# A change to a kernel

A Trainium2 kernel in Tile. Each change is traced through the code before it is run; then its result is given, and at the end why.

## The inputs

From the reference program:

~~~python
kernel_name = 'mk_xattn_ffn_d1_seqx_r2_9b4629'
~~~

The reference program's inputs, by name, type and shape:

~~~text
x: float32 [8, 1024, 512]
ctx_768: float32 [8, 64, 384]
L0_xattn_Wq: float32 [512, 512]
L0_xattn_Wk: float32 [384, 512]
L0_xattn_Wv: float32 [384, 512]
L0_xattn_Wo: float32 [512, 512]
L0_xattn_bo: float32 [512]
L0_ffn_w_gate: float32 [2048, 512]
L0_ffn_w_up: float32 [2048, 512]
L0_ffn_w_down: float32 [512, 2048]
~~~

## The kernel

This version passes the check below. Parts that the changes do not touch are left out, as marked.

~~~python
from contextlib import ExitStack
import concourse.bass as bass
import concourse.tile as tile
from concourse import mybir
from concourse.bass import ts
from concourse.masks import make_identity
from concourse._compat import with_exitstack
F32 = mybir.dt.float32
BF16 = mybir.dt.bfloat16
U16 = mybir.dt.uint16
FP8 = mybir.dt.float8e4
AF = mybir.ActivationFunctionType
ALU = mybir.AluOpType
AX = mybir.AxisListType
PSUM = bass.MemoryType.PSUM
ET = mybir.EngineType
ALL = {ET.PE, ET.Activation, ET.DVE, ET.Pool, ET.SP}
P = 128
HEADS = 8
EPS = 1e-5
CLIP = 1e-5
MAGIC = 12582912.0
# ... lines 23 to 37 left out
):
    nc = tc.nc
    B, S, D = x.shape
    L, C = context.shape[1:]
    FF = w_gate.shape[0]
    ND = D // P
    NC = C // P
    NF = FF // P
    NS = FF // 512
    BL = B * L
    NT = S // P
    NQ = NT // 2
    NU = B * NT
    LEAD = 6
    HALF = FF // 2
    assert D == 512 and L * 2 == P and D == HEADS * 64 and BL == 512
    const = ctx.enter_context(tc.tile_pool(name="const", bufs=1))
    apool = ctx.enter_context(tc.tile_pool(name="apool", bufs=1))
    small = ctx.enter_context(tc.tile_pool(name="small", bufs=4))
    fpool = ctx.enter_context(tc.tile_pool(name="fpool", bufs=2))
    psum = ctx.enter_context(tc.tile_pool(name="psum", bufs=1, space=PSUM))
    ctx.enter_context(tc.manual_schedule(engines=ALL))
    rounds = {"product": [6, 7], "bank": [0, 1, 2, 3, 4, 5], "x": [6], "z": [7], "y": [7]}
    def next_bank(kind, name):
        n = rounds[kind].pop(0)
        rounds[kind].append(n)
        return psum.tile([P, 512], F32, tag=f"bank_{n}", name=name)
    def product(name):
        return next_bank("product", name)
    def bank(name):
        return next_bank("bank", name)
    def transposed(name):
        return bank(name).rearrange("p (n m) -> p n m", n=ND)
    ident = const.tile([P, P], F32, name="ident")
    make_identity(nc, ident)
    six = const.tile([P, 2, P], F32, name="p_sum_6")
    magic = const.tile([P, 1], F32, name="magic")
    nc.vector.memset(magic, MAGIC)
    minus_magic = const.tile([P, 1], F32, name="minus_magic")
    nc.vector.memset(minus_magic, -MAGIC)
    neg_half = const.tile([P, 1], F32, name="neg_half")
    nc.gpsimd.memset(neg_half, -0.5)
    wq_t = const.tile([P, ND, D], F32, name="wq_t")
    wo_sb = const.tile([P, ND, D], F32, name="wo_sb")
    bo_sb = const.tile([P, D], F32, name="bo_sb")
    k_t = const.tile([P, ND, BL], F32, name="k_t")
    v_t = const.tile([P, ND, BL], F32, name="v_t")
    wg_t = const.tile([P, NF, ND // 2, P], U16, name="wg_t")
    arena = const.tile([P, 2 * ND * FF], BF16, name="arena")
    wu_t = arena[:, : ND * FF // 2].bitcast(U16).rearrange("p (n c f) -> p n c f", n=NF, c=ND // 2)
    wd_t = arena[:, ND * FF // 2 :][:, : ND * FF // 2].bitcast(U16)
    wd_t = wd_t.rearrange("p (f d) -> p f d", f=NF // 2)
    sums_room = arena[:, ND * FF :].bitcast(F32).rearrange("p (i n) -> p i n", n=2 * P)
    p_sums = [sums_room[:, i].rearrange("p (c t) -> p c t", c=2) for i in range(4)] + [six]
    value_sums = [
        [sums_room[:, ts(2 + 3 * i + j, 2)] for j in range(3)] for i in range(2)
    ]
    def every_other(pairs, e):
        return pairs.bitcast(FP8).rearrange("p (m e) -> p e m", e=2)[:, e]
    def in_chunks(whole):
        return whole.rearrange("q (c p e) -> q c e p", p=P, e=2)
    def as_chunks(row):
        return row.rearrange("q (c e p) -> q c e p", p=P, e=2)
    score_rooms = [const.tile([P, ND, 512], F32, name=f"score_w_{i}") for i in range(3)]
    value_rooms = [const.tile([P, ND, D], F32, name=f"value_w_{i}") for i in range(3)]
    x_room = const.tile([P, 12 * D], F32, name="x_room")
    ones = x_room[:, 10 * D :][:, :P]
    nc.vector.memset(ones, 1.0)
    ln_room = const.tile([P, 4 * D], F32, name="ln_room")
    room = const.tile([P, 6 * D * 2], F32, name="room")
# ... lines 108 to 113 left out
    LATE = NU - 10
# ... lines 115 to 117 left out
    w_step = const.tile([P, 3], F32, name="w_step")
    w_scale = const.tile([P, 3], F32, name="w_scale")
    x_in = x.rearrange("b (p q r) d -> b q p r d", p=P, q=NQ)
    x_out = out.rearrange("b (p q r) d -> b q p r d", p=P, q=NQ)
    x_tiles = {}
    def load_x(pair):
        t = x_room[:, ts(pair % 6, 2 * D)].rearrange("p (r d) -> p r d", r=2)
        nc.sync.dma_start(out=t, in_=x_in[pair // NQ, pair % NQ])
        x_tiles[pair] = t
    def x_tile(i):
        return x_tiles[i // 2][:, i % 2, :]
    at = 0
    def early(*shape):
        nonlocal at
        n = 2 * shape[0] * shape[1]
        t = arena[:, at : at + n].bitcast(F32).rearrange("p (n d) -> p n d", n=shape[0])
        at += n
        return t
# ... lines 136 to 140 left out
    def transpose_context(c):
        held["context", c] = pt = transposed(f"ctx_tp_{c}")
        for k in range(NC):
            n, d = (0, k) if c == NC else (1 + k, c)
            nc.tensor.transpose(pt[:, k, :], ctx_sb[:, n, ts(d, P)], ident)
    def copy_context(c, copy):
        frm = held["context", c][:, :NC, :]
        if c == NC:
            copy(ctx_t[:, :, : 2 * L], frm)
        else:
            copy(ctx_t[:, c, 2 * L :], frm.rearrange("p n m -> p (n m)"))
    early_cols, late_cols = slice(0, 2 * L), slice(2 * L, BL)
    def project_context(w_sb, j, cols, name):
        pm = bank(f"{name}_{j}")[:, : cols.stop - cols.start]
        for c in range(NC):
            nc.tensor.matmul(
                pm, lhsT=w_sb[:, c, ts(j, P)], rhs=ctx_t[:, c, cols],
                start=(c == 0), stop=(c == NC - 1),
            )
        held[name, j] = pm
    def copy_projected(to, j, cols, name, copy):
        copy(to[:, j, cols], held[name, j])
    def transpose_wq(j):
        held["wq", j] = pt = transposed(f"wq_tp_{j}")
        for n in range(ND):
            nc.tensor.transpose(pt[:, n, :], wq_sb[:, n, ts(j, P)], ident)
    def centre_wq(j):
        row = held["wq", j].rearrange("p n m -> p (n m)")
        st = small.tile([P, 6], F32, tag="st", name=f"st_wq_{j}")
        nc.vector.bn_stats(st, row)
        mv = small.tile([P, 2], F32, tag="mv", name=f"mv_wq_{j}", bufs=8)
        nc.vector.bn_aggr(mv, st)
        nc.vector.tensor_scalar(wq_t[:, j, :], row, mv[:, 0:1], None, ALU.subtract)
    score_w, value_w = {}, {}
    held = {}
    def score_products(two, c):
        for b in (2 * two, 2 * two + 1):
            score_w[b] = score_rooms[b % 3]
        pm = [bank(f"score_ps_{two}_{c}_{h}") for h in range(2)]
        for j in range(ND):
            for h in range(2):
                rows = slice(64 * h, 64 * h + 64)
                nc.tensor.matmul(
                    pm[h][:, ts(j, P)], lhsT=wq_t[rows, j, ts(c, P)],
                    rhs=k_t[rows, j, ts(two, 2 * L)], start=True, stop=True,
                )
        held["score", c] = pm
    def score_copies(two, c, h, copy):
        frm = held["score", c][h].rearrange("p (j b l) -> p b j l", j=ND, b=2)
        for b in range(2):
            to = score_w[2 * two + b][:, c, :].rearrange("p (j h l) -> p h j l", j=ND, h=2)
            copy(to[:, h], frm[:, b])
    def value_products(two, j):
        for b in (2 * two, 2 * two + 1):
            value_w[b] = value_rooms[b % 3]
        pm = [bank(f"value_ps_{two}_{j}_{h}") for h in range(2)]
        for h in range(2):
            rows = slice(64 * h, 64 * h + 64)
            nc.tensor.matmul(
                pm[h], lhsT=v_t[rows, j, ts(two, 2 * L)], rhs=wo_sb[rows, j, :],
                start=True, stop=True,
            )
        held["value", j] = pm
    def value_copies(two, j, h, copy):
        for b in range(2):
            to = value_w[2 * two + b][64 * h : 64 * h + 64, j, :]
            frm = held["value", j][h][64 * b : 64 * b + 64, :]
            if j == 0 and h == 0:
                nc.vector.tensor_tensor(to, frm, bo_sb[64 * b : 64 * b + 64, :], ALU.add)
            else:
                copy(to, frm)
    def norm_stats(src, name, gain):
        mv = mean_var(src, name)
        return mv, inverse_std(mv, name, gain)
    def mean_var(src, name):
        st = small.tile([P, 6], F32, tag="st", name=f"st_{name}")
        nc.vector.bn_stats(st, src)
        mv = small.tile([P, 2], F32, tag="mv", name=f"mv_{name}", bufs=8)
        nc.vector.bn_aggr(mv, st)
        return mv
    def inverse_std(mv, name, gain):
        ve = small.tile([P, 1], F32, tag="ve", name=f"ve_{name}")
        nc.gpsimd.tensor_scalar(ve, mv[:, 1:2], EPS, gain, ALU.add, ALU.mult)
        rs = small.tile([P, 1], F32, tag="rs", name=f"rs_{name}", bufs=8)
        nc.gpsimd.tensor_tensor(rs, ve, neg_half, ALU.pow)
        return rs
    def act_scale(am, steps, name, dq=None):
        step = small.tile([P, 1], F32, tag="step", name=f"step_{name}")
        nc.vector.tensor_scalar(step, am, CLIP, 1.0 / 127.0, ALU.max, ALU.mult)
        scale = small.tile([P, 1], F32, tag="scale", name=f"scale_{name}")
        nc.vector.reciprocal(scale, step)
        if dq is None:
            dq = small.tile([P, 2], F32, tag="dq", name=f"dq_{name}")
        n = steps.shape[1]
        nc.vector.tensor_scalar(dq[:, :n], steps, step, None, ALU.mult)
        return scale, dq
    def split(src, name):
        halves = apool.tile([P, 2, D], U16, tag=f"{name[0]}2", name=f"split_{name}")
        nc.gpsimd.tensor_copy(halves, src.bitcast(U16).rearrange("p (d h) -> p h d", h=2))
        halves_t = apool.tile([P, 2 * ND, P], U16, tag=f"{name[0]}2_t", name=f"split_t_{name}")
        nc.sync.dma_start_transpose(out=halves_t, in_=halves.rearrange("p h d -> p (h d)"))
        return halves_t
    def join(copy, halves_t, name):
        whole = apool.tile(
            [P, ND, P], F32, tag=f"{name[0]}_t", name=f"{name[0]}_t_{name}", bufs=1 + (name[0] == "p")
        )
        copy(
            whole.rearrange("p c t -> p (c t)").bitcast(U16).rearrange("p (m h) -> p h m", h=2),
            halves_t.rearrange("p (h c) t -> p h (c t)", h=2),
        )
        return whole
    class Attention:
        def __init__(self, i):
            self.i, self.b, self.name = i, i // NT, f"a{i}"
        def transpose_x(self):
            self.x = x_tile(self.i)
            self.pt = transposed(f"x_tp_{self.name}")
            for c in range(ND):
                nc.tensor.transpose(self.pt[:, c, :], self.x[:, ts(c, P)], ident)
        def copy_x(self):
            self.x_t = apool.tile([P, ND, P], F32, tag="x_t", name=f"x_t_{self.name}")
            nc.scalar.copy(self.x_t, self.pt)
        def split_x(self):
            self.x = x_tile(self.i)
            self.x2_t = split(self.x, f"x_{self.name}")
        def join_x(self):
            self.x_t = join(nc.scalar.copy, self.x2_t, f"x_{self.name}")
        def split_p(self):
            self.p2_t = split(self.p.rearrange("p h l -> p (h l)"), f"p_{self.name}")
        def join_p(self):
            self.p_t = join(nc.gpsimd.tensor_copy, self.p2_t, f"p_{self.name}")
        def stats(self):
            _, self.rs = norm_stats(x_tile(self.i), self.name, 64.0)
        def scores(self, chunks):
            if chunks[0] == 0:
                self.pm = product(f"scores_{self.name}")
            for c in chunks:
                nc.tensor.matmul(
                    self.pm, lhsT=self.x_t[:, c, :], rhs=score_w[self.b][:, c, :],
                    start=(c == 0), stop=(c == ND - 1),
                )
        def softmax(self, between):
            self.less_maximum()
            self.exponentials()
            between()
            self.sums()
            self.probabilities()
        def less_maximum(self):
            pm = self.pm.rearrange("p (h l) -> p h l", h=HEADS)
            mx = small.tile([P, HEADS], F32, tag="mx", name=f"mx_{self.name}")
            nc.vector.tensor_reduce(mx, pm, AX.X, ALU.max)
            self.p = apool.tile([P, HEADS, L], F32, tag="p", name=f"p_{self.name}", bufs=2)
            nc.vector.tensor_tensor(
                self.p, pm, mx.unsqueeze(2).to_broadcast([P, HEADS, L]), ALU.subtract
            )
        def exponentials(self):
            nc.scalar.activation(self.p, self.p, AF.Exp, scale=self.rs)
        def sums(self):
            sm = small.tile([P, HEADS], F32, tag="sm", name=f"sm_{self.name}")
            nc.vector.tensor_reduce(sm, self.p, AX.X, ALU.add)
            self.rc = small.tile([P, HEADS], F32, tag="rc", name=f"rc_{self.name}")
            nc.vector.reciprocal(self.rc, sm)
        def probabilities(self):
            rc = self.rc.unsqueeze(2).to_broadcast([P, HEADS, L])
            nc.gpsimd.tensor_tensor(self.p, self.p, rc, ALU.mult)
        def transpose_p(self):
            self.pt = transposed(f"p_tp_{self.name}")
            p = self.p.rearrange("p h l -> p (h l)")
            for j in range(ND):
                nc.tensor.transpose(self.pt[:, j, :], p[:, ts(j, P)], ident)
        def copy_p(self):
            self.p_t = apool.tile([P, ND, P], F32, tag="p_t", name=f"p_t_{self.name}", bufs=2)
            nc.scalar.copy(self.p_t, self.pt)
        def output(self, chunks):
            if chunks[0] == 0:
                self.pm = product(f"attn_{self.name}")
            for j in chunks:
                nc.tensor.matmul(
                    self.pm, lhsT=self.p_t[:, j, :], rhs=value_w[self.b][:, j, :],
                    start=(j == 0), stop=(j == ND - 1),
                )
        def residual(self):
            nc.vector.tensor_tensor(self.x, self.pm, self.x, ALU.add)
    def block(b, i, j):
        return value_w[b][:, ts(i, 2), ts(j, 2 * P)]
    def value_sum(b, i):
        s6, s1, s7 = value_sums[b % 2]
        if i == 0:
            nc.gpsimd.tensor_tensor(s6, block(b, 0, 0), block(b, 0, 1), ALU.add)
        elif i == 1:
            nc.gpsimd.tensor_tensor(block(b, 0, 1), block(b, 0, 1), block(b, 1, 1), ALU.subtract)
        elif i == 2:
            nc.gpsimd.tensor_tensor(s1, block(b, 1, 1), s6, ALU.subtract)
        else:
            nc.vector.scalar_tensor_tensor(s7, s1, -1.0, block(b, 1, 0), ALU.mult, ALU.subtract)
    class Pair:
        def __init__(self, i):
            self.tiles = att[2 * i], att[2 * i + 1]
            self.b, self.name, self.banks = self.tiles[0].b, f"pair{i}", {}
        def p(self, t, i):
            return self.tiles[t].p_t[:, ts(i, 2), :]
        def sum(self, i):
            p11, p12, p21, p22 = (self.p(t, i) for t in range(2) for i in range(2))
            a, b, op = (
                (p11, p21, ALU.subtract), (p11, p22, ALU.add), (p11, p12, ALU.add),
                (p22, p12, ALU.subtract), (p21, p22, ALU.add),
            )[i]
            nc.gpsimd.tensor_tensor(p_sums[i], a, b, op)
        def product(self, which):
            s6, s1, s7 = value_sums[self.b % 2]
            p, w, first = {
                "x1": (self.p(0, 0), block(self.b, 0, 1), True),
                "x2": (p_sums[1], s1, False),
                "x3": (self.p(1, 1), s7, False),
                "x4": (p_sums[3], block(self.b, 1, 0), False),
                "z1": (p_sums[0], block(self.b, 0, 0), True),
                "z2": (p_sums[4], s6, False),
                "y": (p_sums[2], block(self.b, 1, 1), True),
            }[which]
            if first:
                self.banks[which[0]] = next_bank(which[0], f"{which[0]}_{self.name}")
            pm = self.banks[which[0]][:, : 2 * P]
            for c in range(2):
                nc.tensor.matmul(
                    pm, lhsT=p[:, c, :], rhs=w[:, c, :], start=first and c == 0,
                    stop=c == 1, skip_group_check=not first,
                )
            t, n, op = {
                "x1": (0, 1, ALU.add), "x2": (1, 1, ALU.add), "x3": (1, 0, ALU.subtract),
                "x4": (0, 0, ALU.subtract), "z1": (1, 0, ALU.subtract), "z2": (1, 1, ALU.add),
                "y": (0, 1, ALU.add),
            }[which]
            to = self.tiles[t].x[:, ts(n, 2 * P)]
            return lambda: nc.vector.tensor_tensor(to, to, pm, op)
    class FeedForward:
        def __init__(self, i):
            self.i, self.name = i, f"f{i}"
            self.last = i == NU - 1
        def stats(self):
            self.x = x_tile(self.i)
            self.mv, self.rs = norm_stats(self.x, self.name, 1.0)
        def normalise(self):
            self.ln = ln_room[:, ts(self.i % 2, D)]
            nc.vector.tensor_scalar(
                self.ln, self.x, self.mv[:, 0:1], self.rs, ALU.subtract, ALU.mult
            )
        def scale_x(self):
            am = small.tile([P, 1], F32, tag="am", name=f"am_x_{self.name}")
            nc.vector.tensor_reduce(am, self.ln, AX.X, ALU.max, apply_absolute_value=True)
            late = late_dq[:, ts(self.i % 8, 2)] if self.i >= LATE else None
            self.scale, self.dq = act_scale(am, w_step[:, 0:2], f"x_{self.name}", late)
        def quantise_x(self):
            self.round_x()
            self.shrink_x()
            self.turn_x()
        def round_x(self):
            nc.scalar.activation(self.ln, self.ln, AF.Identity, bias=magic, scale=self.scale)
        def shrink_x(self):
            self.xq = fpool.tile([P, D], BF16, tag="xq", name=f"xq_{self.name}", bufs=1)
            nc.gpsimd.tensor_scalar(
                as_chunks(self.xq), in_chunks(self.ln), -MAGIC, 1.0, ALU.add, ALU.mult
            )
        def turn_x(self):
            if self.i >= LATE:
                self.xq_t = late_xq_t[:, ts(self.i % 8, ND), :]
            else:
                self.xq_t = fpool.tile([P, ND, P], BF16, tag="xq_t", name=f"xq_t_{self.name}")
            nc.sync.dma_start_transpose(out=self.xq_t, in_=self.xq)
        def gate_up(self, s):
            if s == 0:
                self.h, self.ps = [], {}
                n = 4 if self.last else 2
                self.am = small.tile([P, n], F32, tag="am_h", name=f"am_h_{self.name}")
            if s % 2 == 0:
                self.h.append(h_rooms[(2 * self.i + s // 2) % 3])
            pg = bank(f"g_{self.name}_{s}")
            pu = bank(f"u_{self.name}_{s}")
            for ps, w_t in ((pg, wg_t), (pu, wu_t)):
                for c in range(ND):
                    rhs = w_t[:, ts(s, 4), c // 2, :].bitcast(FP8)
                    nc.tensor.matmul(
                        ps, lhsT=self.xq_t[:, c, :],
                        rhs=rhs.rearrange("p n (f e) -> p n e f", e=2)[:, :, c % 2],
                        start=(c == 0), stop=(c == ND - 1),
                    )
            self.ps[s] = pg, pu
        def intermediate(self, s):
            self.gated(s)
            self.largest(s)
        def gated(self, s):
            pg, pu = self.ps[s]
            h = self.h[s // 2]
            sg = ln_room[:, 2 * D + s % 2 * D :][:, :D]
            nc.scalar.activation(sg, pg, AF.Silu, scale=self.dq[:, 0:1])
            nc.vector.scalar_tensor_tensor(
                h[:, ts(s % 2, 512)], pu, self.dq[:, 1:2], sg, ALU.mult, ALU.mult
            )
        def largest(self, s):
            h = self.h[s // 2]
            if self.last:
                part = h[:, ts(s % 2, 512)]
                nc.vector.tensor_reduce(
                    self.am[:, s : s + 1], part, AX.X, ALU.max, apply_absolute_value=True
                )
            elif s % 2 == 1:
                nc.vector.tensor_reduce(
                    self.am[:, s // 2 : s // 2 + 1], h, AX.X, ALU.max, apply_absolute_value=True
                )
        def scale_h(self):
            am = small.tile([P, 1], F32, tag="am", name=f"am_{self.name}")
            nc.vector.tensor_reduce(am, self.am, AX.X, ALU.max)
            self.scale, self.dq = act_scale(am, w_step[:, 2:3], f"h_{self.name}")
        def quantise_h(self):
            self.hq_t = hq_t_rooms[self.i % 2]
            for i in range(2):
                h = self.h[i]
                nc.scalar.activation(h, h, AF.Identity, bias=magic, scale=self.scale)
                hq = hq_rooms[i]
                nc.gpsimd.tensor_scalar(
                    as_chunks(hq), in_chunks(h), -MAGIC, 1.0, ALU.add, ALU.mult
                )
                nc.sync.dma_start_transpose(out=self.hq_t[:, ts(i, NF // 2), :], in_=hq)
        def output(self):
            pm = product(f"down_{self.name}")
            for f in range(NF):
                nc.tensor.matmul(
                    pm, lhsT=self.hq_t[:, f, :], rhs=every_other(wd_t[:, f // 2, :], f % 2),
                    start=(f == 0), stop=(f == NF - 1),
                )
            nc.vector.scalar_tensor_tensor(
                self.x, pm, self.dq[:, 0:1], self.x, ALU.mult, ALU.add
            )
            pair = self.i // 2
            if self.i == NU - 2:
                nc.sync.dma_start(out=x_out[pair // NQ, pair % NQ][:, 0, :], in_=self.x)
            elif self.i % 2 == 1:
                nc.sync.dma_start(out=x_out[pair // NQ, pair % NQ], in_=x_tiles[pair])
        def quantise_h_last(self):
            self.hq_t = last_hq_t
            h = self.h[0]
            for q in range(2):
                nc.scalar.activation(
                    h[:, ts(q, 512)], h[:, ts(q, 512)], AF.Identity, bias=magic, scale=self.scale
                )
            nc.vector.tensor_scalar(self.h[1], self.h[1], self.scale, MAGIC, ALU.mult, ALU.add)
            nc.vector.tensor_scalar(
                as_chunks(hq_rooms[1]), in_chunks(self.h[1]), -MAGIC, 1.0, ALU.add, ALU.mult
            )
            for q in range(2):
                nc.gpsimd.tensor_scalar(
                    as_chunks(hq_rooms[0][:, ts(q, 512)]), in_chunks(h[:, ts(q, 512)]),
                    -MAGIC, 1.0, ALU.add, ALU.mult,
                )
            for i in (1, 0):
                nc.sync.dma_start_transpose(
                    out=self.hq_t[:, ts(i, NF // 2), :], in_=hq_rooms[i]
                )
# ... lines 498 to 521 left out
    def load_chunk(n):
        i, c = divmod(n, 4)
        w = weights[i][0]
        t = spare[places[i][c]]
        if i < 2:
            nc.sync.dma_start(
                out=t.rearrange("p (n d) -> p n d", d=D),
                in_=w[ts(c, 4 * P), :].rearrange("(n p) d -> p n d", p=P),
            )
        else:
            nc.sync.dma_start(out=t, in_=w[ts(c, P), :])
        chunks[i, c] = t
    sums = [small.tile([P, 4], F32, tag=f"wsum_{i}", name=f"wsum_{i}", bufs=1) for i in range(3)]
    unused = arena[:, 6 * NC * D :][:, :2048]
    def chunk_sum(n, on_scalar):
        i, c = divmod(n, 4)
        t, to = chunks[i, c], sums[i][:, c : c + 1]
        if on_scalar:
            nc.scalar.activation(unused, t, AF.Abs, accum_out=to)
        else:
            nc.vector.tensor_reduce(to, t, AX.X, ALU.add, apply_absolute_value=True)
    def weight_total(i):
        held["total", i] = small.tile([P, 1], F32, tag="wtot", name=f"wtot_{i}")
        nc.vector.tensor_reduce(held["total", i], sums[i], AX.X, ALU.add)
    def spread_total(i):
        held["mean", i] = pm = product(f"wtot_ps_{i}")
        nc.tensor.matmul(pm[:, 0:1], lhsT=ones, rhs=held["total", i], start=True, stop=True)
    def weight_scale(i):
        nc.vector.tensor_scalar(
            w_step[:, i : i + 1], held["mean", i][:, 0:1], 1.0 / (FF * D), CLIP, ALU.mult, ALU.max
        )
        nc.vector.reciprocal(w_scale[:, i : i + 1], w_step[:, i : i + 1])
    rounded_by = {}
    def part(n):
        return chunks[n // 8, n % 8 // 2][:, ts(n % 2, 1024)]
    def round_half(n, where):
        scale = w_scale[:, n // 8 : n // 8 + 1]
        rounded_by[n] = where
        if where == "a":
            nc.scalar.activation(part(n), part(n), AF.Identity, bias=magic, scale=scale)
        else:
            engine = nc.vector if where == "v" else nc.gpsimd
            engine.tensor_scalar(part(n), part(n), scale, MAGIC, ALU.mult, ALU.add)
    def shrink_half(n):
        tag = ("x2", "p2", "x2_t", "p2_t")[n % 4]
        held["half", n] = wq = apool.tile([P, 2 * D], BF16, tag=tag, name=f"wq_{n}")
        if rounded_by[n] == "a":
            nc.gpsimd.tensor_scalar(wq, part(n), -MAGIC, 1.0, ALU.add, ALU.mult)
        else:
            held["half", n] = signs = wq[:, :D].bitcast(FP8)
            nc.scalar.activation(signs, part(n), AF.Sign, bias=minus_magic, saturate=False)
    def clip_half(n):
        wq = held["half", n]
        clipped = apool.tile([P, 2 * D], FP8, tag="clipped", name=f"clipped_{n}", bufs=2)
        held["half", n] = clipped
        nc.vector.tensor_scalar(clipped, wq, -1.0, 1.0, ALU.max, ALU.min, saturate=False)
    def turn_half(n):
        i, c, g = n // 8, n % 8 // 2, n % 2
        w_t = weights[i][1]
        if i < 2:
            to = w_t[:, 4 * c + 2 * g :][:, :2].rearrange("p n c f -> p (n c) f")
        else:
            to = w_t[:, ts(g, 4), ts(c, P)]
        nc.sync.dma_start_transpose(out=to, in_=held["half", n].bitcast(U16))
    att = [Attention(i) for i in range(NU)]
    ffn = [FeedForward(i) for i in range(NU)]
    both = list(range(ND // 2)), list(range(ND // 2, ND))
    every = list(range(ND))
# ... lines 590 to 599 left out
    copies = {"a": nc.scalar.copy, "v": nc.vector.tensor_copy}
    def ffn_stats(part):
        f = ffn[0]
        if part == "a":
            f.x = x_tile(0)
            f.mv = mean_var(f.x, f.name)
        elif part == "b":
            f.rs = inverse_std(f.mv, f.name, 1.0)
        elif part == "c":
            f.normalise()
            f.scale_x()
        else:
            {"d": f.round_x, "e": f.shrink_x, "f": f.turn_x}[part]()
    def keep(table, i, value):
        table[i] = value
# ... lines 615 to 658 left out
    order = """
        load.0 load.1 load.2 load.6 load_x.0 load.3 chunk.0 chunk.1 chunk.2 chunk.3 context.3
        load.4 load.5 copy_context.3.v load_x.1 chunk.4 k.2 k.0 copy_k.2.v k.1 copy_k.0.a k.3
        copy_k.1.v wq.1 copy_k.3.v wq.2 centre_wq.1 wq.3 context.1 context.2 copy_context.1.a
        context.0 centre_wq.2 copy_context.2.a transpose_x.0 copy_context.0.a copy_x.0
        centre_wq.3 wq.0 chunk.5 chunk.6 chunk.7 mean_var.0 load_x.2 v.1 centre_wq.0 v.0
        inverse_std.0 copy_v.1.a v.3 sum.0.a v_late.1 copy_v.3.v mean_var.1 copy_v.0.v
        inverse_std.1 score.3 sum.1.v score.1 score_copies.3.a k_late.0 score_copies.1.a
        score_copies.3.v sum.2.a score_copies.1.v copy_v_late.1.v copy_k_late.0.v score.0
        sum.3.a score.2 score_copies.0.v k_late.3 score_copies.2.v score_copies.2.a total.0
        score_copies.0.a spread.0 v_late.2 copy_k_late.3.a scale.0 round.0.v round.5.a
        round.6.g value.3 mean_var.3 round.4.g shrink.0 round.2.v v_late.3 inverse_std.3
        value_copies.3.a turn.0 value_copies.3.v round.3.a value.0 mean_var.2 sum.4.a scores.0
        value_copies.0.v inverse_std.2 copy_v_late.2.v sum.5.a round.1.v copy_v_late.3.v
        transpose_x.1 maximum.0 sum.6.a v.2 k_late.1 copy_v.2.a sum.7.v exp.0 v_late.0
        copy_x.1 value_copies.0.a scores.1 sums.0 shrink.1 total.1 copy_v_late.0.v
        probabilities.0 mean_var.5 shrink.2 turn.1 copy_k_late.1.v inverse_std.5 round.7.a
        mean_var.4 turn.2 transpose_p.0 transpose_x.2 shrink.3 maximum.1 value.2 copy_p.0
        chunk.8 copy_x.2 inverse_std.4 chunk.9 spread.1 value.1 clip.3 shrink.4 scale.1 turn.3
        scores.2 value_copies.2.a value_copies.1.v round.13.g turn.4 exp.1 shrink.5
        value_copies.2.v value_copies.1.a round.9.g clip.5 shrink.6 transpose_x.3 sums.1
        round.14.g turn.5 attend.0 copy_x.3 maximum.2 probabilities.1 round.12.a turn.6
        round.8.g sum.9.v exp.2 shrink.7 round.15.a scores.3 round.10.g shrink.8 clip.7
        chunk.10 sums.2 round.11.g turn.7 shrink.9 residual.0 probabilities.2 transpose_p.1
        ffn.a shrink.10 chunk.11 transpose_x.4 k_late.2 maximum.3 copy_p.1 copy_x.4 sum.10.v
        exp.3 attend.1 turn.9 shrink.11 turn.8 copy_k_late.2.a sums.3 turn.11 sum.8.v sum.11.a
        probabilities.3 transpose_p.2 turn.10 scores.4 shrink.12 copy_p.2 total.2 residual.1
        shrink.13 clip.12 turn.12 transpose_x.5 maximum.4 shrink.14 spread.2 turn.13 copy_x.5
        scale.2 shrink.15 attend.2 round.21.a round.17.v turn.14 round.16.g clip.15 exp.4
        load_x.3 round.20.g round.22.v turn.15 shrink.16 sums.4 round.18.g transpose_p.3
        turn.16 shrink.17 residual.2 scores.5 ffn.b copy_p.3 round.19.g turn.17 mean_var.6
        shrink.18 probabilities.4 ffn.c turn.18 shrink.19 attend.3 inverse_std.6 round.23.g
        shrink.20 turn.19 maximum.5 ffn.d turn.20 shrink.21 exp.5 transpose_p.4 residual.3
        ffn.e transpose_x.6 copy_p.4 clip.21 ffn.f copy_x.6 sums.5 attend.4 shrink.22 turn.21
        probabilities.5 shrink.23 turn.22 turn.23 residual.4
    """
    for entry in order.split():
        kind, n, *on = entry.split(".")
        kinds[kind](int(n) if n.isdigit() else n, *on)
    loaded = LEAD // 2 + 1
    def quantised(k):
        if k < NU - 11:
            return [k + 1]
        late = {NU - 11: 10, NU - 10: 8, NU - 8: 6, NU - 6: 4}
        if k in late:
            return [NU - late[k], NU - late[k] + 1]
        return [NU - 2] if k == NU - 4 else []
    def downs(k):
        late = NU - 7
        if k < late:
            return [k - 1] if k > 0 else []
        return {late: [], NU - 1: [NU - 3, NU - 2], NU: [NU - 1]}.get(k, [k - 2])
    pairs = [Pair(i) for i in range(NU // 2)]
    rounds["product"] = rounds["bank"]
    for k in range(NU + 1):
        f = ffn[k] if k < NU else None
        a = att[k + LEAD] if k + LEAD < NU else None
        prev = att[k + LEAD - 1] if k == 0 else None
        after = att[k + LEAD + 1] if k + LEAD + 1 < NU else None
        quant, extra = ([ffn[i] for i in quantised(k)] + [None, None])[:2]
        pair = pairs[(k + LEAD - 2) // 2] if 2 <= k <= NU - LEAD + 1 else None
        parts = [("y", "x1", "z1", "x2"), ("x3", "z2", "x4")][k % 2] if pair else ()
        if k % 2 == 0 and loaded < NU // 2:
            load_x(loaded)
            loaded += 1
        if quant:
            quant.stats()
        if k > 0 and a:
            ffn[k - 1].quantise_h()
        if a:
            nc.scalar.preload_act_table(AF.Exp)
        if after:
            if k > 0:
                after.split_x()
            after.stats()
        if a:
            a.scores(every)
        def part(i):
            return pair.product(parts[i]) if i < len(parts) else lambda: None
        def between():
            if k == 0:
                after.copy_x()
            nc.scalar.preload_act_table(AF.Silu)
            read()
            if quant:
                quant.normalise()
        if k == 0:
            prev.transpose_p()
            prev.copy_p()
            after.transpose_x()
        if a:
            read = part(0)
            a.softmax(between)
            a.split_p()
        elif quant:
            quant.normalise()
        if pair and k % 2 == 0:
            pair.sum(3)
            pair.sum(4)
        if prev:
            prev.output(both[0])
        if f:
            f.gate_up(0)
            if not a:
                part(0)()
            f.intermediate(0)
        if prev:
            prev.output(both[1])
            prev.residual()
        part(1)()
        if extra:
            extra.stats()
        if f:
            f.gate_up(1)
        read = part(2)
        if f:
            f.gated(1)
        read()
        if f:
            f.largest(1)
            if not a:
                ffn[k - 1].quantise_h()
        if quant:
            quant.scale_x()
        if extra:
            extra.normalise()
        if k == NU - 3:
            ffn[NU - 1].normalise()
        if f:
            f.gate_up(2)
            f.intermediate(2)
        part(3)()
        if after and k > 0:
            after.join_x()
        if extra:
            extra.scale_x()
        if k == NU - 3:
            ffn[NU - 1].scale_x()
        if f:
            f.gate_up(3)
            f.intermediate(3)
        if a:
            a.join_p()
        for q in (quant, extra, ffn[NU - 1] if k == NU - 3 else None):
            if q:
                q.quantise_x()
        if k == NU - 4:
            ffn[NU - 1].stats()
        if a and k % 2 == 1:
            for i in (2, 0, 1):
                pairs[(k + LEAD) // 2].sum(i)
        for b, step in ((0, k), ((k + LEAD) // NT, (k + LEAD) % NT)):
            if step < 3 and b < B and (b > 0 or step == k):
                for i in ((0, 1), (2,), (3,))[step]:
                    value_sum(b, i)
        if f:
            f.scale_h()
            if f.last:
                f.quantise_h_last()
        if a:
            two, at = divmod(a.i, 2 * NT)
            if two + 1 < B // 2:
                if 8 <= at < 12:
                    score_products(two + 1, at - 8)
                    for h in range(2):
                        score_copies(two + 1, at - 8, h, nc.scalar.copy)
                elif 12 <= at:
                    value_products(two + 1, at - 12)
                    for h in range(2):
                        value_copies(two + 1, at - 12, h, nc.scalar.copy)
        for i in downs(k):
            if i == NU - 1:
                ffn[i].output_last()
            else:
                ffn[i].output()
_INS = [
    "x", "ctx_768", "L0_xattn_Wq", "L0_xattn_Wk", "L0_xattn_Wv", "L0_xattn_Wo", "L0_xattn_bo",
    "L0_ffn_w_gate", "L0_ffn_w_up", "L0_ffn_w_down",
]
_OUTS = [((8, 1024, 512), "float32")]
def kernel(**inputs):
# ... lines 840 to 843 left out
    from concourse.bass_utils import run_bass_kernel_spmd as _run
    nc = _bacc.Bacc("TRN2", target_bir_lowering=False, num_devices=1)
    arrays, args = {}, []
    for name in _INS:
        a = _np.ascontiguousarray(inputs[name])
        arrays[f"in_{name}_dram"] = a
        args.append(nc.dram_tensor(f"in_{name}_dram", a.shape, _mybir.dt.from_np(a.dtype), kind="ExternalInput").ap())
    for i, (shape, dtype) in enumerate(_OUTS):
        dt = _mybir.dt.from_np(_np.dtype(dtype))
        args.append(nc.dram_tensor(f"out_{i}_dram", shape, dt, kind="ExternalOutput").ap())
    with _tile.TileContext(nc) as tc:
        xattn_ffn_kernel(tc, *args)
    r = _run(nc, [arrays], core_ids=[0])
    got = tuple(r.results[0][f"out_{i}_dram"] for i in range(len(_OUTS)))
    return got[0]
~~~

## The check

Each version is built for the chip and then run in the instruction-level simulator with its race detector on. The run must end, and the outputs must be finite and agree with the reference within bounds. A version can fail by a data race, a semaphore race, a deadlock, NaN or inf, wrong values, a read of memory that it has not written, or a refusal by the build. The simulator fills memory that was never written with NaN and refuses most reads of bytes that still belong to an earlier tile. Tile gives a tile its slot at its first write; tiles of one tag take their slots in the order in which the code first writes them, while other ready work may be reordered; a deadlock over slots is found when the kernel is built. The race detector takes semaphore waits and drains, with what follows from them, as order. Queue order serves between TensorE's matmuls and transposes, except in the row-tile case below; on another engine it does not order a compute instruction's write after an earlier compute instruction's read, whatever the distance. It also counts as data races, when nothing orders them, two engines on one PSUM bank and 32-partition quadrant, reads included; two matmuls from different row tiles of one tiling mode into one bank and quadrant; and two Pool instructions in which different Q7 cores both read or both write the same 16 partitions, the cores being counted from each operand's start partition. A wait on an engine's compute instruction covers its earlier compute instructions. Most reads of SBUF or PSUM bytes last written under another tensor's name are refused, padding included.

## Change 1, to the kernel above

~~~diff
--- before.py
+++ after.py
@@ -70,7 +70,7 @@
         return bank(name).rearrange("p (n m) -> p n m", n=ND)
     ident = const.tile([P, P], F32, name="ident")
     make_identity(nc, ident)
-    six = const.tile([P, 2, P], F32, name="p_sum_6")
+    six = const.tile([P, 2, P], F32, name="block_sum")
     magic = const.tile([P, 1], F32, name="magic")
     nc.vector.memset(magic, MAGIC)
     minus_magic = const.tile([P, 1], F32, name="minus_magic")
@@ -88,10 +88,10 @@
     wd_t = arena[:, ND * FF // 2 :][:, : ND * FF // 2].bitcast(U16)
     wd_t = wd_t.rearrange("p (f d) -> p f d", f=NF // 2)
     sums_room = arena[:, ND * FF :].bitcast(F32).rearrange("p (i n) -> p i n", n=2 * P)
-    p_sums = [sums_room[:, i].rearrange("p (c t) -> p c t", c=2) for i in range(4)] + [six]
-    value_sums = [
+    block_sums = [sums_room[:, i].rearrange("p (c t) -> p c t", c=2) for i in range(4)] + [six]
+    score_sums, value_sums = (
         [sums_room[:, ts(2 + 3 * i + j, 2)] for j in range(3)] for i in range(2)
-    ]
+    )
     def every_other(pairs, e):
         return pairs.bitcast(FP8).rearrange("p (m e) -> p e m", e=2)[:, e]
     def in_chunks(whole):
@@ -221,7 +221,7 @@
     def inverse_std(mv, name, gain):
         ve = small.tile([P, 1], F32, tag="ve", name=f"ve_{name}")
         nc.gpsimd.tensor_scalar(ve, mv[:, 1:2], EPS, gain, ALU.add, ALU.mult)
-        rs = small.tile([P, 1], F32, tag="rs", name=f"rs_{name}", bufs=8)
+        rs = small.tile([P, 1], F32, tag="rs", name=f"rs_{name}", bufs=12)
         nc.gpsimd.tensor_tensor(rs, ve, neg_half, ALU.pow)
         return rs
     def act_scale(am, steps, name, dq=None):
@@ -242,7 +242,7 @@
         return halves_t
     def join(copy, halves_t, name):
         whole = apool.tile(
-            [P, ND, P], F32, tag=f"{name[0]}_t", name=f"{name[0]}_t_{name}", bufs=1 + (name[0] == "p")
+            [P, ND, P], F32, tag=f"{name[0]}_t", name=f"{name[0]}_t_{name}", bufs=2
         )
         copy(
             whole.rearrange("p c t -> p (c t)").bitcast(U16).rearrange("p (m h) -> p h m", h=2),
@@ -258,7 +258,7 @@
             for c in range(ND):
                 nc.tensor.transpose(self.pt[:, c, :], self.x[:, ts(c, P)], ident)
         def copy_x(self):
-            self.x_t = apool.tile([P, ND, P], F32, tag="x_t", name=f"x_t_{self.name}")
+            self.x_t = apool.tile([P, ND, P], F32, tag="x_t", name=f"x_t_{self.name}", bufs=2)
             nc.scalar.copy(self.x_t, self.pt)
         def split_x(self):
             self.x = x_tile(self.i)
@@ -285,11 +285,15 @@
             between()
             self.sums()
             self.probabilities()
-        def less_maximum(self):
-            pm = self.pm.rearrange("p (h l) -> p h l", h=HEADS)
+        def new_p(self):
+            self.p = apool.tile([P, HEADS, L], F32, tag="p", name=f"p_{self.name}", bufs=2)
+        def less_maximum(self, scores=None):
+            if scores is None:
+                scores = self.pm.rearrange("p (h l) -> p h l", h=HEADS)
+                self.new_p()
+            pm = scores
             mx = small.tile([P, HEADS], F32, tag="mx", name=f"mx_{self.name}")
             nc.vector.tensor_reduce(mx, pm, AX.X, ALU.max)
-            self.p = apool.tile([P, HEADS, L], F32, tag="p", name=f"p_{self.name}", bufs=2)
             nc.vector.tensor_tensor(
                 self.p, pm, mx.unsqueeze(2).to_broadcast([P, HEADS, L]), ALU.subtract
             )
@@ -321,41 +325,36 @@
                 )
         def residual(self):
             nc.vector.tensor_tensor(self.x, self.pm, self.x, ALU.add)
-    def block(b, i, j):
-        return value_w[b][:, ts(i, 2), ts(j, 2 * P)]
-    def value_sum(b, i):
-        s6, s1, s7 = value_sums[b % 2]
-        if i == 0:
-            nc.gpsimd.tensor_tensor(s6, block(b, 0, 0), block(b, 0, 1), ALU.add)
-        elif i == 1:
-            nc.gpsimd.tensor_tensor(block(b, 0, 1), block(b, 0, 1), block(b, 1, 1), ALU.subtract)
-        elif i == 2:
-            nc.gpsimd.tensor_tensor(s1, block(b, 1, 1), s6, ALU.subtract)
-        else:
-            nc.vector.scalar_tensor_tensor(s7, s1, -1.0, block(b, 1, 0), ALU.mult, ALU.subtract)
-    class Pair:
-        def __init__(self, i):
-            self.tiles = att[2 * i], att[2 * i + 1]
-            self.b, self.name, self.banks = self.tiles[0].b, f"pair{i}", {}
-        def p(self, t, i):
-            return self.tiles[t].p_t[:, ts(i, 2), :]
-        def sum(self, i):
-            p11, p12, p21, p22 = (self.p(t, i) for t in range(2) for i in range(2))
-            a, b, op = (
-                (p11, p21, ALU.subtract), (p11, p22, ALU.add), (p11, p12, ALU.add),
-                (p22, p12, ALU.subtract), (p21, p22, ALU.add),
-            )[i]
-            nc.gpsimd.tensor_tensor(p_sums[i], a, b, op)
+    def block(w, i, j):
+        return w[:, ts(i, 2), ts(j, 2 * P)]
+    def weight_sums(w, sums):
+        w11, w12, w21, w22 = (block(w, i, j) for i in range(2) for j in range(2))
+        nc.gpsimd.tensor_tensor(sums[0], w11, w12, ALU.add)
+        nc.gpsimd.tensor_tensor(w12, w22, w12, ALU.subtract)
+        nc.gpsimd.tensor_tensor(sums[1], sums[0], w22, ALU.subtract)
+        nc.gpsimd.tensor_tensor(sums[2], w21, sums[1], ALU.subtract)
+    class Seven:
+        def __init__(self, name, lefts, w, sums):
+            self.name, self.lefts, self.w, self.sums, self.banks = name, lefts, w, sums, {}
+        def left(self, t, i):
+            return self.lefts[t][:, ts(i, 2), :]
+        def add(self, order):
+            p11, p12, p21, p22 = (self.left(t, i) for t in range(2) for i in range(2))
+            for i in order:
+                a, b, op = (
+                    (p11, p21, ALU.subtract), (p11, p22, ALU.add), (p11, p12, ALU.add),
+                    (p12, p22, ALU.subtract), (p21, p22, ALU.add),
+                )[i]
+                nc.gpsimd.tensor_tensor(block_sums[i], a, b, op)
         def product(self, which):
-            s6, s1, s7 = value_sums[self.b % 2]
             p, w, first = {
-                "x1": (self.p(0, 0), block(self.b, 0, 1), True),
-                "x2": (p_sums[1], s1, False),
-                "x3": (self.p(1, 1), s7, False),
-                "x4": (p_sums[3], block(self.b, 1, 0), False),
-                "z1": (p_sums[0], block(self.b, 0, 0), True),
-                "z2": (p_sums[4], s6, False),
-                "y": (p_sums[2], block(self.b, 1, 1), True),
+                "x1": (self.left(0, 0), block(self.w, 0, 1), True),
+                "x2": (block_sums[1], self.sums[1], False),
+                "x3": (self.left(1, 1), self.sums[2], False),
+                "x4": (block_sums[3], block(self.w, 1, 0), False),
+                "z1": (block_sums[0], block(self.w, 0, 0), True),
+                "z2": (block_sums[4], self.sums[0], False),
+                "y": (block_sums[2], block(self.w, 1, 1), True),
             }[which]
             if first:
                 self.banks[which[0]] = next_bank(which[0], f"{which[0]}_{self.name}")
@@ -365,9 +364,36 @@
                     pm, lhsT=p[:, c, :], rhs=w[:, c, :], start=first and c == 0,
                     stop=c == 1, skip_group_check=not first,
                 )
+            return pm
+    class Pair:
+        def __init__(self, i):
+            self.tiles = att[2 * i], att[2 * i + 1]
+            self.b, self.name = self.tiles[0].b, f"pair{i}"
+        def start_scores(self):
+            lefts = [t.x_t for t in self.tiles]
+            self.seven = Seven(f"s_{self.name}", lefts, score_w[self.b], score_sums)
+        def start_output(self):
+            lefts = [t.p_t for t in self.tiles]
+            self.seven = Seven(f"o_{self.name}", lefts, value_w[self.b], value_sums)
+        def scores(self, which):
+            pm = self.seven.product(which)
+            if which == "y":
+                for t in self.tiles:
+                    t.new_p()
+            t, n = {"y": (0, 1), "x1": (0, 1), "z1": (1, 0), "x2": (1, 1)}.get(
+                which, {"x3": (1, 0), "z2": (1, 1), "x4": (0, 0)}.get(which)
+            )
+            to = self.tiles[t].p.rearrange("p h l -> p (h l)")[:, ts(n, 2 * P)]
+            if which in ("y", "z1", "x2", "x4"):
+                return lambda: nc.scalar.copy(to, pm)
+            if which == "x1":
+                return lambda: nc.vector.tensor_tensor(to, to, pm, ALU.subtract)
+            return lambda: nc.vector.tensor_tensor(to, pm, to, ALU.subtract)
+        def output(self, which):
+            pm = self.seven.product(which)
             t, n, op = {
-                "x1": (0, 1, ALU.add), "x2": (1, 1, ALU.add), "x3": (1, 0, ALU.subtract),
-                "x4": (0, 0, ALU.subtract), "z1": (1, 0, ALU.subtract), "z2": (1, 1, ALU.add),
+                "x1": (0, 1, ALU.subtract), "x2": (1, 1, ALU.subtract), "x3": (1, 0, ALU.add),
+                "x4": (0, 0, ALU.add), "z1": (1, 0, ALU.subtract), "z2": (1, 1, ALU.add),
                 "y": (0, 1, ALU.add),
             }[which]
             to = self.tiles[t].x[:, ts(n, 2 * P)]
@@ -695,14 +721,14 @@
     for entry in order.split():
         kind, n, *on = entry.split(".")
         kinds[kind](int(n) if n.isdigit() else n, *on)
-    loaded = LEAD // 2 + 1
+    load_x(4)
     def quantised(k):
         if k < NU - 11:
             return [k + 1]
         late = {NU - 11: 10, NU - 10: 8, NU - 8: 6, NU - 6: 4}
         if k in late:
             return [NU - late[k], NU - late[k] + 1]
-        return [NU - 2] if k == NU - 4 else []
+        return {NU - 5: [NU - 2], NU - 4: [NU - 1]}.get(k, [])
     def downs(k):
         late = NU - 7
         if k < late:
@@ -710,113 +736,142 @@
         return {late: [], NU - 1: [NU - 3, NU - 2], NU: [NU - 1]}.get(k, [k - 2])
     pairs = [Pair(i) for i in range(NU // 2)]
     rounds["product"] = rounds["bank"]
+    FIRST = NT // 2
     for k in range(NU + 1):
         f = ffn[k] if k < NU else None
-        a = att[k + LEAD] if k + LEAD < NU else None
-        prev = att[k + LEAD - 1] if k == 0 else None
-        after = att[k + LEAD + 1] if k + LEAD + 1 < NU else None
         quant, extra = ([ffn[i] for i in quantised(k)] + [None, None])[:2]
-        pair = pairs[(k + LEAD - 2) // 2] if 2 <= k <= NU - LEAD + 1 else None
-        parts = [("y", "x1", "z1", "x2"), ("x3", "z2", "x4")][k % 2] if pair else ()
-        if k % 2 == 0 and loaded < NU // 2:
-            load_x(loaded)
-            loaded += 1
+        alone = att[k + LEAD] if k < 2 else None
+        after = att[k + LEAD + 2] if k + LEAD + 2 < NU else None
+        even = k % 2 == 0
+        scored = pairs[(k + LEAD) // 2] if even and FIRST <= (k + LEAD) // 2 < NU // 2 else None
+        soft = pairs[(k + LEAD - 1) // 2] if not even and FIRST <= (k + LEAD - 1) // 2 < NU // 2 else None
+        joined = pairs[(k + LEAD - 2) // 2] if even and FIRST <= (k + LEAD - 2) // 2 < NU // 2 else None
+        done = pairs[(k + 3) // 2] if not even and 3 <= k < NU - 6 else None
+        if k == NU - 6:
+            done = pairs[-1]
+        if k == 0:
+            prev = att[LEAD - 1]
+            prev.transpose_p()
+            prev.copy_p()
+            att[LEAD + 1].transpose_x()
+            att[LEAD + 1].stats()
         if quant:
             quant.stats()
-        if k > 0 and a:
+        if soft:
+            for t in (1, 0):
+                soft.tiles[t].sums()
+            soft.tiles[1].probabilities()
+        if k > 0 and f:
             ffn[k - 1].quantise_h()
-        if a:
+        if soft:
+            soft.tiles[1].split_p()
+            soft.tiles[0].probabilities()
+        if joined and k < NU - 6:
+            joined.tiles[0].join_p()
+        if after:
+            after.split_x()
+            after.stats()
+        def part(which):
+            if scored:
+                return scored.scores(which)
+            return done.output(which) if done else lambda: None
+        if alone:
             nc.scalar.preload_act_table(AF.Exp)
-        if after:
-            if k > 0:
-                after.split_x()
-            after.stats()
-        if a:
-            a.scores(every)
-        def part(i):
-            return pair.product(parts[i]) if i < len(parts) else lambda: None
-        def between():
-            if k == 0:
-                after.copy_x()
-            nc.scalar.preload_act_table(AF.Silu)
-            read()
-            if quant:
+            alone.scores(every)
+            def between():
+                if k == 0:
+                    att[LEAD + 1].copy_x()
+                nc.scalar.preload_act_table(AF.Silu)
                 quant.normalise()
+            alone.softmax(between)
+            alone.split_p()
         if k == 0:
-            prev.transpose_p()
-            prev.copy_p()
-            after.transpose_x()
-        if a:
-            read = part(0)
-            a.softmax(between)
-            a.split_p()
-        elif quant:
+            prev.output(both[0])
+        if k == NU - 6:
+            f.gate_up(0)
+        read = part("y")
+        read()
+        part("x1")()
+        if quant and not alone:
             quant.normalise()
-        if pair and k % 2 == 0:
-            pair.sum(3)
-            pair.sum(4)
-        if prev:
-            prev.output(both[0])
+        if soft:
+            soft.tiles[0].split_p()
         if f:
-            f.gate_up(0)
-            if not a:
-                part(0)()
+            if k != NU - 6:
+                f.gate_up(0)
             f.intermediate(0)
-        if prev:
+        if k == 0:
             prev.output(both[1])
             prev.residual()
-        part(1)()
+        part("z1")()
+        part("x2")()
         if extra:
             extra.stats()
         if f:
             f.gate_up(1)
-        read = part(2)
-        if f:
             f.gated(1)
-        read()
+        part("x3")()
+        part("z2")()
         if f:
             f.largest(1)
-            if not a:
-                ffn[k - 1].quantise_h()
         if quant:
             quant.scale_x()
+        if scored:
+            t = scored.tiles[1]
+            t.less_maximum(t.p)
         if extra:
             extra.normalise()
-        if k == NU - 3:
-            ffn[NU - 1].normalise()
+        if not even and 5 + k // 2 < NU // 2:
+            load_x(5 + k // 2)
         if f:
             f.gate_up(2)
             f.intermediate(2)
-        part(3)()
-        if after and k > 0:
+        part("x4")()
+        if after:
             after.join_x()
+        if scored:
+            t = scored.tiles[0]
+            t.less_maximum(t.p)
         if extra:
             extra.scale_x()
-        if k == NU - 3:
-            ffn[NU - 1].scale_x()
         if f:
             f.gate_up(3)
-            f.intermediate(3)
-        if a:
-            a.join_p()
-        for q in (quant, extra, ffn[NU - 1] if k == NU - 3 else None):
+            f.gated(3)
+        for q in (quant, extra):
             if q:
                 q.quantise_x()
-        if k == NU - 4:
-            ffn[NU - 1].stats()
-        if a and k % 2 == 1:
-            for i in (2, 0, 1):
-                pairs[(k + LEAD) // 2].sum(i)
-        for b, step in ((0, k), ((k + LEAD) // NT, (k + LEAD) % NT)):
-            if step < 3 and b < B and (b > 0 or step == k):
-                for i in ((0, 1), (2,), (3,))[step]:
-                    value_sum(b, i)
+        if scored:
+            nc.scalar.preload_act_table(AF.Exp)
+            for t in (1, 0):
+                scored.tiles[t].exponentials()
+            nc.scalar.preload_act_table(AF.Silu)
+        if f:
+            f.largest(3)
+        if soft:
+            soft.tiles[1].join_p()
+            if k == NU - 7:
+                soft.tiles[0].join_p()
+        if alone:
+            alone.join_p()
+        if even and 2 <= k < NU - 6 or k == NU - 7:
+            following = pairs[(k + 5) // 2]
+            following.start_output()
+            following.seven.add((2, 0, 1, 3, 4))
+        elif not even and k < NU - 8:
+            following = pairs[(k + LEAD + 1) // 2]
+            following.start_scores()
+            following.seven.add((2, 0, 1, 3, 4))
+        b, at = divmod(k + LEAD + 2, NT)
+        if at == 0 and b < B:
+            weight_sums(score_w[b], score_sums)
+        if k == 2 or at == 4 and b < B:
+            weight_sums(value_w[0 if k == 2 else b], value_sums)
         if f:
             f.scale_h()
             if f.last:
                 f.quantise_h_last()
-        if a:
-            two, at = divmod(a.i, 2 * NT)
+        if k + LEAD < NU:
+            two, at = divmod(k + LEAD, 2 * NT)
             if two + 1 < B // 2:
                 if 8 <= at < 12:
                     score_products(two + 1, at - 8)
~~~

### Trace

1. Hunks in order.
 - `six` is renamed, and `p_sums` becomes `block_sums`. `score_sums, value_sums` unpack a generator over `sums_room` indices 4..9 and 10..15.
 - Tag `rs` goes to bufs=12, and tag `x_t` to bufs=2 in both `join` and `copy_x`.
 - `new_p` is split out of `less_maximum`, which may now work in place on `p`.
 - `block`, `weight_sums` and `Seven` replace the old `Pair` mathematics, with negated x terms. `Pair.scores` is new and uses banks 6 and 7.
 - `load_x` moves, with slots `pair % 6`. `quantised` changes for k=59 and k=60.
 - The main loop is rebuilt. Scores, softmax and output go by pairs. Tags `p`, `p2`, `p2_t`, `p_t`, `x2_t`, `xq` and the SP, Pool, ACT, DVE and PE queues are touched.

2. Constants. The output is (8, 1024, 512), so B=8, S=1024, NT=8, NU=64. `gate_up` runs to s=3 and NS=FF//512, so FF=2048. `sums_room` has 4·2048·2/4/256 = 16 rows of 256 floats. `block_sums` use rows 0..3, and the last `value_sums` entry is `ts(7, 2)` = 14:16. This fits.

3. Is the sign change consistent? New w12 is w22−w12, `sums[1]` is w11+w12−w22, `sums[2]` is w21−`sums[1]`, and `block_sums[3]` is p12−p22. Each of the four x products is the negative of the old one, and bank 6 accumulates them. `output` flips all four x ops and leaves y, z1 and z2 alone, so it agrees. For `scores`, (0,1) is y−X1 = (p11+p12)w22 − p11(w22−w12) = p12·w22 + p11·w12, which is right. (1,0) is X3−z1, (1,1) is z2−X2, and (0,0) is X4, in the same shape as `output`.

4. Are the four quarters of `p` written before the reductions? Tile 1 gets (1,0) from z1 then x3, and (1,1) from x2 then z2. `t.less_maximum(t.p)` for tile 1 follows `part("z2")()`. Tile 0 gets (0,1) from y then x1, and (0,0) from x4, with its reduction after x4. All bytes are written first, under the same tile.

5. Banks. y takes bank 7 and is read by `read()` at once, and z1 then takes a new tile in bank 7. x1..x4 share bank 6, each read before the next matmul is emitted. The operands are legal: ACT and DVE read PSUM, with one PSUM input per DVE instruction, and Pool reads only SBUF.

6. Weight lifetimes. `weight_sums(score_w[1], ...)` comes at the end of k=0. The first score pair is 4 at k=2, with its `add` at k=1. `value_sums` for b=0 are made at k=2 and used at k=3 by pair 3. For b=1 they are made at k=4 and used from k=5. For b=7 they are made at k=52 and used at k=53 by pair 28. Room reuse: `score_products` at k=2..5 fills rooms 2 and 0, and b=0 is last scored at k=1. At k=18..21 it fills rooms 1 and 2, whose b=1 and b=2 uses end at k=8 and k=16. These hold.

7. x slots. At odd k, `load_x(5 + k // 2)` reuses the slot of tiles k−3 and k−2, and tile k−2 is output at k−1. k=1 loads pair 5, which `split_x` needs at k=2. The last load is pair 31 at k=53. In the late part, `quantised(59)` is [62], and pair 31 is output at k=58, so that x is complete.

8. Do the two `x_t` slots suffice? `join_x` at k fills the slot of tile k+6. At k=2 it follows x4 of pair 4, the last product that reads those tiles' sums and lefts. It is also emitted after the `add` at k=1. The slots suffice.

9. `p_t`, bufs 2. At odd k, `done` (pair (k+3)//2) reads both slots in its parts. `soft.tiles[1].join_p()` for the next pair comes after them, and tile 0 is joined at the next even k. At k=57 both are joined, then added, and used at k=58. That order works.

10. `p2_t` has the default of `apool`, bufs=1. At odd k the code has `soft.tiles[1].split_p()`, later `soft.tiles[0].split_p()`, and only near the end `soft.tiles[1].join_p()`. The second `split_p` issues `nc.sync.dma_start_transpose(out=halves_t, ...)` into the only `p2_t` slot. The last reader of tile 1's `p2_t` is that `join_p`, which runs as `nc.gpsimd.tensor_copy`. So the tile 0 transpose waits on SP for a Pool instruction emitted later. Does that alone make a cycle?

11. An ordinary trip, k=3, quant = ffn[4], no extra. After tile 0's transpose, SP holds `load_x(6)` and `turn_x` of ffn 4. Before tile 1's `join_p`, Pool holds tile 0's `split_p` copy and `shrink_x` of ffn 4. The copy needs `p2`, which tile 1's earlier transpose frees. `shrink_x` needs `xq`, freed by ffn 3's `turn_x` at k=2, and `ln` rounded by ACT. ACT's `join_x` reads `x2_t`, whose transpose precedes tile 0's on SP. Nothing before `join_p` needs a later SP entry. Pool reaches `join_p`, the slot is freed, and SP goes on: no cycle on this trip.

12. Which odd trip has an extra? `late` has keys 53, 54, 56 and 58, and NU−11=53 is odd. `quantised(53)` is [54, 55]. There `soft` is pairs[(53+5)//2] = pairs[29], which is below 32, so it is present.

13. Trip k=53 by queue.
 SP: tile 1 (att 59) `p2_t` transpose; `split_x` transpose; tile 0 (att 58) `p2_t` transpose; `load_x(31)`; `turn_x` of ffn 54; `turn_x` of ffn 55.
 Pool: tile 0's `split_p` copy; `inverse_std` of ffn 55; `shrink_x` of ffn 54; `shrink_x` of ffn 55; `join_p` of tile 1.
 The loop `for q in (quant, extra)` is emitted before `soft.tiles[1].join_p()`.
 `xq` is `fpool.tile([P, D], BF16, tag="xq", ..., bufs=1)`, so `shrink_x` of ffn 55 needs `turn_x` of ffn 54 to have read ffn 54's `xq`.

14. The chain closes. `turn_x` 54 is behind tile 0's transpose on SP. That transpose waits for tile 1's `join_p` to release `p2_t`. `join_p` is behind `shrink_x` 55 on Pool. `shrink_x` 55 waits for `turn_x` 54 to release `xq`. `ctx.enter_context(tc.manual_schedule(engines=ALL))` names Pool and SP, which by its name keeps each engine in the written order. Then nothing can leave the ring.

15. Could the old code meet it? It ran `a.split_p()` and `a.join_p()` for one tile per trip, so no second `p2_t` transpose stood in front of the two `turn_x` calls. The new split of tile 0 ahead of tile 1's join supplies one missing edge, and the move of the join behind the quantise loop supplies the other.

16. Other trips with two quantisations are k=54, 56 and 58, all even. `soft` is None there, and tile 0's `join_p` stands near the top. They are clear. `output_last`, the late rooms and `last_hq_t` are in lines left out and are not judged.

17. Weighing. The mathematics, the lifetimes of weights, `x_t`, `p_t` and banks, and the written-before-read checks agree. The fault is the four-way slot ring at k=53 over `p2_t` and `xq`, and it needs only that SP and Pool keep their written order. A slot deadlock is found at the build, before any value is computed. The remaining doubt is whether the manual schedule lets `turn_x` pass the blocked transpose. The forecast is a deadlock.

Verdict before the run: it deadlocks (chance of passing: 14 in 100).

### Result

The version deadlocked.

~~~text
DeadlockException: Deadlock detected!
Tile split_t_p_a58_9908 (needed by I-9909, InstDmaTransposeAnt from kernel.py::241) is waiting for a slot of tag 'p2_t' of pool 'apool' (bufs=1); all of that tag's slots are held by split_t_p_a59_9882.
Tile xq_f55_10007 (needed by I-10008, InstTensorScalarPtr from kernel.py::426) is waiting for a slot of tag 'xq' of pool 'fpool' (bufs=1); all of that tag's slots are held by xq_f54_10003.
If the tiles on a line above must be live at the same time, raise bufs= for their tag or give some of them another tag.
  line 909, in kernel: with _tile.TileContext(nc) as tc:
~~~

## Trying a fix

Steps 13 and 14 found this fault. `split_t_p_a58_9908` is tile 0's transpose, waiting for the `p2_t` slot that `split_t_p_a59_9882` holds until tile 1's `join_p`. `xq_f55_10007` is the shrink standing before that join on Pool, waiting for `xq_f54_10003`, whose `turn_x` stands behind the transpose on SP.

~~~diff
--- before.py
+++ after.py
@@ -838,4 +838,8 @@
             f.gate_up(3)
             f.gated(3)
+        if soft:
+            soft.tiles[1].join_p()
+            if k == NU - 7:
+                soft.tiles[0].join_p()
         for q in (quant, extra):
             if q:
@@ -848,8 +852,4 @@
         if f:
             f.largest(3)
-        if soft:
-            soft.tiles[1].join_p()
-            if k == NU - 7:
-                soft.tiles[0].join_p()
         if alone:
             alone.join_p()
~~~

Tile 1's `join_p` now precedes both shrinks on Pool, so it frees `p2_t` without waiting for either `turn_x`; the transpose and the turns can follow. Its `p_t` slot is released by the done pair's products, all written by `part("x4")`, so no new ring appears. No tile or byte is added. At k=57 both joins stay in order, before the sums. What remains is a second fault, such as a race or wrong values, that the build failure hid. Chance of passing: 80 in 100.

The patched version passed the check.

The pass confirms that joining before the quantise loop ends the deadlock, and shows no second fault; the patched version was not run on a chip. The patch cures the fault for the check and keeps the pairwise split. It gives up one freedom: on trips with `soft`, the Pool shrinks now stand behind the join and what that waits for. A second `xq` or `p2_t` slot would also open the ring, but needs room; no run tested either.

## Why change 1 failed

The rule is that a tile waits while all slots of its tag are held; it comes from the message. That SP and Pool keep the written order comes from `manual_schedule(engines=ALL)`, and the stall fits it.

A trip with one quantisation has no second `xq` to wait for. In the first kernel, one tile was split per trip and `a.join_p()` stood before the quantise loop.

On a chip. The build stops while the instructions are being ordered, so no program exists and nothing reaches a chip.

The trace in hindsight. The forecast was right, by the real cause. Steps 10 to 14 decided it.

One side remark is false. Step 16, of trips 54, 56 and 58: "tile 0's `join_p` stands near the top". At 58 the guard `if joined and k < NU - 6` skips it; that join ran at k=57. The conclusion for 58 stands.

Step 14 rested on the name of `manual_schedule`; the stall agrees with it. The patched version's pass bears out the sign change, weight rooms, `x_t`, `p_t` and banks of steps 3 to 9, and shows no fault in the left-out late code that step 16 did not judge.

To carry over. When a pipeline begins to split two tiles before joining the first, list each in-order queue between split and join for every tag whose slots can all be held at once, on the trips where another stage doubles its work as well as on a steady trip.
